# A change to a kernel

A Trainium2 kernel in raw Bass for eight cores. Each change is traced through the code before it is run; then its result is given, and at the end why.

## The inputs

From the reference program:

~~~python
kernel_name = 'mk_seq_postln_d1_jaxref_1024_76fb9e'
def setup_inputs(seed: int = 0):
    np.random.seed(seed)
    _w = jnp.asarray
    def _L0_attn_setup():
        import jax, jax.numpy as jnp
        import numpy as np
        N_HEADS = 16
        ROPE_BASE = 10000.0
        def _rope_tables(seq_len, d_head, dtype):
            inv_freq = 1.0 / ROPE_BASE ** (jnp.arange(0, d_head, 2, dtype=jnp.float32) / d_head)
            t = jnp.arange(seq_len, dtype=jnp.float32)
            freqs = t[:, None] * inv_freq[None, :]
            return (jnp.cos(freqs).astype(dtype), jnp.sin(freqs).astype(dtype))
        def _apply_rope(x, cos, sin):
            half = x.shape[-1] // 2
            x1, x2 = (x[..., :half], x[..., half:])
            return jnp.concatenate([x1 * cos - x2 * sin, x2 * cos + x1 * sin], axis=-1)
        key = jax.random.key(seed)
        k1, k2, k3 = jax.random.split(key, 3)
        d_model = 1024
        x = jax.random.normal(k1, (2, 2048, d_model), dtype=jnp.float32)
        w_qkv = jax.random.normal(k2, (d_model, 3 * d_model), dtype=jnp.float32) * d_model ** (-0.5)
        w_out = jax.random.normal(k3, (d_model, d_model), dtype=jnp.float32) * d_model ** (-0.5)
        return {'x': x, 'w_qkv': w_qkv, 'w_out': w_out}
    _L0_attn_in = _L0_attn_setup()
    def _L0_ffn_setup():
        import jax, jax.numpy as jnp
        import numpy as np
        HIDDEN = 1024
        INNER = 4096
        def _weight_quant(w):
            scale = 1.0 / jnp.clip(jnp.mean(jnp.abs(w)), 1e-05)
            wq = jnp.clip(jnp.round(w * scale), -1.0, 1.0) / scale
            return w + jax.lax.stop_gradient(wq - w)
        def _act_quant(x):
            scale = 127.0 / jnp.clip(jnp.max(jnp.abs(x), axis=-1, keepdims=True), 1e-05)
            xq = jnp.clip(jnp.round(x * scale), -128.0, 127.0) / scale
            return x + jax.lax.stop_gradient(xq - x)
        def _bitlinear(x, w):
            return jnp.einsum('bsi,oi->bso', _act_quant(x), _weight_quant(w))
        key = jax.random.key(seed)
        k0, k1, k2, k3 = jax.random.split(key, 4)
        x = jax.random.normal(k0, (4, 2048, HIDDEN), dtype=jnp.float32)
        w_gate = jax.random.normal(k1, (INNER, HIDDEN), dtype=jnp.float32) / np.sqrt(HIDDEN)
        w_up = jax.random.normal(k2, (INNER, HIDDEN), dtype=jnp.float32) / np.sqrt(HIDDEN)
        w_down = jax.random.normal(k3, (HIDDEN, INNER), dtype=jnp.float32) / np.sqrt(INNER)
        return {'x': x, 'w_gate': w_gate, 'w_up': w_up, 'w_down': w_down}
    _L0_ffn_in = _L0_ffn_setup()
    _d = {
        "L0_attn_x": _L0_attn_in["x"],
        "L0_attn_w_qkv": _L0_attn_in["w_qkv"],
        "L0_attn_w_out": _L0_attn_in["w_out"],
        "L0_ffn_w_gate": _L0_ffn_in["w_gate"],
        "L0_ffn_w_up": _L0_ffn_in["w_up"],
        "L0_ffn_w_down": _L0_ffn_in["w_down"],
    }
    _x0 = _d["L0_attn_x"]
    _d["L0_attn_x"] = jax.random.normal(jax.random.fold_in(jax.random.key(seed), 1), (8, 2048, 1024), dtype=_x0.dtype)
    del _x0
    return _d
~~~

## The kernel

This version passes the check below. Parts that the changes do not touch are left out, as marked.

~~~python
import contextlib
import numpy as np
import ml_dtypes
import concourse.bass as bass
import concourse.mybir as mybir
from concourse.bass_utils import run_bass_kernel_spmd
F32 = mybir.dt.float32
F16 = mybir.dt.float16
BF16 = mybir.dt.bfloat16
FP8 = mybir.dt.float8e4
AF = mybir.ActivationFunctionType
ALU = mybir.AluOpType
AXX = mybir.AxisListType.X
S = 2048
D = 1024
H = 16
DH = 64
NP = 8
INNER = 4096
NT = 16
NW = INNER * D
CSTAB = 25.0
UN = 2048
INV2PI = float(np.float32(1.0 / (2.0 * np.pi)))
TPI_HI = float(np.float32(2.0 * np.pi))
TPI_LO = float(np.float32(2.0 * np.pi - np.float64(np.float32(2.0 * np.pi))))
PI_CL = float(np.nextafter(np.float32(np.pi), np.float32(0.0)))
# ... lines 28 to 30 left out
CONST_VALS = [0.0, -CSTAB, 1e-5, RND16, -RND16]
NCST = 16
SB0 = 16512
SBEND = 229368
class Waits:
    def __init__(self, e):
        self.e = e
        self.passed = {}
    def fresh(self, s, v):
        if v <= self.passed.get(s.name, 0):
            return False
        self.passed[s.name] = v
        return True
    def wait_ge(self, s, v):
        if self.fresh(s, v):
            self.e.wait_ge(s, v)
    def on(self, ins, s, v):
        if self.fresh(s, v):
            ins.wait_op(s, v, "sem-ge")
        return ins
# ... lines 51 to 72 left out
    def at(self, table, k):
        return table.get(k, ())
NK = 4
NR = 7
NE = 5
NDIAG = 3
STEPS = [(c, j, kc) for c in range(NP) for j in range(4) for kc in range(4 * j + 3)]
NSTEP = len(STEPS)
NIT = NSTEP // 2 + 1
NFILL = 64 * (NP - 1)
NPRE = 15
def plan_phase1():
    P = Plan()
# ... lines 86 to 96 left out
    for c in range(7):
        if c + 2 < 8:
            k = next(k for k in range(len(rest)) if rest[k][0] != "B" or rest[k][2] < 16 - NK)
            seq += rest[:k] + [("qk", c + 2)]
            seq += rest[k:per]
# ... lines 102 to 104 left out
    def kept(u):
        return u[0] == "B" and u[2] >= 16 - NK
# ... lines 107 to 111 left out
    def top_up(i):
        if len(P.slot) < len(loads):
            P.slot.append(i)
            P.ord.append(uses[i])
            uses[i] += 1
            return [("load", len(P.slot) - 1)]
        return []
# ... lines 119 to 125 left out
    def put(table, k, v):
        table.setdefault(k, []).append(v)
    def after(n, fn):
        later.append((clock[0] + n, fn))
    def tick():
        clock[0] += 1
        due = [f for d, f in later if d <= clock[0]]
        later[:] = [(d, f) for d, f in later if d > clock[0]]
        for f in due:
            f()
        return clock[0]
    roped = set()
    def rope(c, w):
        def fin():
            put(P.rope, clock[0], (c, w))
            roped.add((c, w))
        def swap(half):
            put(P.swap, clock[0], (c, w, half))
            if half:
                after(11 if c else 5, fin)
        after(1 if c == 0 else 2, lambda: swap(0))
        after(1 if c == 0 else 3, lambda: swap(1))
    thr_due = []
    thr_done = set()
    def put_sp(jobs):
        for job in jobs:
            put(P.sp, clock[0], job)
    P.terns = []
    P.hold = {}
    def item():
        u = seq.pop(0)
        k = clock[0]
        if kept(u):
            L = P.load_of[("A", u[1], u[2])]
        else:
            L = taken[0]
# ... lines 162 to 165 left out
        if u[0] == "qk":
            after(2, lambda: put_sp(top_up(i)))
        elif u[0] == "A":
            if u[2] < 16 - NK or u[1] == 2:
                after(2, lambda: put_sp(top_up(i)))
            if u[2] == 15:
# ... lines 172 to 176 left out
            def store():
                put_sp([("tern", n)])
                put_sp(top_up(i))
# ... lines 180 to 198 left out
    got = 0.0
    rate = len(seq) / float(NSTEP - 52)
    early = {"tg": 0, "tu": 0, "wo": 0, "in": 0}
    nwo = [0]
    c = 0
    aoput = set()
    def last_pair():
# ... lines 206 to 216 left out
            def put_wo(q):
                put(P.wo, clock[0], q)
                nwo[0] += 1
                i = P.slot[P.load_of[("wo", q)]]
                if i < 4:
                    put_sp([("tu", i)])
            for q in range(4):
                after(1 + q, lambda q=q: put_wo(q))
        if early["wo"] and not early["in"] and nwo[0] == 4 and 4 * (NP - 1) in aoput:
# ... lines 226 to 238 left out
            after(n + 10, lambda: put(P.norm1b, clock[0], 1))
    for it in range(NIT):
        s = 2 * it
        pf0 = done_f
        pre = []
        pthr = []
        if s < NSTEP:
            c, j, kc = STEPS[s]
            if j == 0 and kc == 0:
                while not all((c, w) in roped for w in range(2)):
# ... lines 249 to 255 left out
        for q in (s - 2, s - 1):
            if 0 <= q < NSTEP and STEPS[q][2] == 4 * STEPS[q][1] + 2:
                n = 4 * STEPS[q][0] + STEPS[q][1]
                def norm(n=n):
                    put(P.norm, clock[0], n)
                    after(2, lambda: (put_sp([("ao", n)]), aoput.add(n)))
                lead = 4 if STEPS[q][0] < NP - 1 else 2
                if STEPS[q][2] == 4 * STEPS[q][1] + 2:
                    after(lead, norm)
        f0 = done_f
        thr = []
        if s < NSTEP:
            share += 5.4 if c == 0 else 3.56
            while done_f < NFILL and share >= 1:
# ... lines 270 to 301 left out
def build_program():
    nc = bass.Bass("TRN2", target_bir_lowering=False)
    d_x = nc.dram_tensor("x", [S, D], F32, kind="ExternalInput").ap()
    d_xu = nc.dram_tensor("xu", [8, 128, UN], F32, kind="ExternalInput").ap()
    d_wqk = nc.dram_tensor("wqk", [8, 128, UN], F32, kind="ExternalInput").ap()
    d_wv = nc.dram_tensor("wv", [4, 128, UN], F32, kind="ExternalInput").ap()
    d_wo = nc.dram_tensor("wo", [4, 128, UN], F32, kind="ExternalInput").ap()
    d_wg = nc.dram_tensor("wg", [16, 128, UN], F32, kind="ExternalInput").ap()
    d_wu = nc.dram_tensor("wu", [16, 128, UN], F32, kind="ExternalInput").ap()
    d_wd = nc.dram_tensor("wd", [16, 128, UN], F32, kind="ExternalInput").ap()
    d_cst = nc.dram_tensor("cst", [128, NCST], F32, kind="ExternalInput").ap()
    d_pos = nc.dram_tensor("pos", [128, 512], F32, kind="ExternalInput").ap()
    d_ones = nc.dram_tensor("ones", [128, 128], F32, kind="ExternalInput").ap()
    d_out = nc.dram_tensor("out", [S, D], F32, kind="ExternalOutput").ap()
    d_tern = [nc.dram_tensor(f"tern{m}", [128, 16 * UN], FP8, kind="Internal").ap()
              for m in range(2)]
    d_aor = nc.dram_tensor("aor", [NP, 128, S], BF16, kind="Internal").ap()
    d_hq = nc.dram_tensor("hqs", [NT, 128, INNER], F16, kind="Internal").ap()
    d_y1 = nc.dram_tensor("y1s", [NT, 128, D], F32, kind="Internal").ap()
    d_tab = nc.dram_tensor("tab", [3, 32, S], BF16, kind="Internal").ap()
    P = plan_phase1()
    es = contextlib.ExitStack()
    with es:
        def sem(name):
            return es.enter_context(nc.semaphore(name))
        def sems(name, n):
            return [sem(f"{name}{i}") for i in range(n)]
        place = {"n": 0}
        def at(name, off, shape, dt):
            place["n"] += 1
            size = int(np.prod(shape[1:])) * mybir.dt.size(dt)
            assert SB0 + off + size <= SBEND, (off, shape)
            t = nc.alloc_sbuf_tensor_at(f"{name}_{place['n']}", [shape[0], int(np.prod(shape[1:]))],
                                        dt, offset=SB0 + off)
            v = t[:]
            if len(shape) == 3:
                v = v.rearrange("p (a b) -> p a b", a=shape[1])
            if len(shape) == 4:
                v = v.rearrange("p (a b c) -> p a b c", a=shape[1], b=shape[2])
            return v
        K = 1024
        cst = at("cst", 0, [128, NCST], F32)
        ones = at("ones", 320, [128, 128], F32)
        part = at("part", 832, [128, 3, 16], F32)
        wsc = at("wsc", 1024, [128, 16], F32)
        tiny = at("tiny", 1088, [128, 64], F32)
        dsc = at("dsc", 64, [128, NT], F32)
        st2 = at("st2", 128, [128, 40], F32)
        st = at("st", 1344, [128, 180], F32)
        onesb = at("onesb", 2080, [128, 32], BF16)
        O = 2208
        o_xT = O
        o_V = o_xT + 32 * K
        o_QK = o_V + 32 * K
        o_cs = o_QK + 24 * K
        o_E = o_cs + 8 * K
        o_LR = o_E + 10 * K
        o_ao = o_LR + 8 * K
        o_wqk = o_ao + 2 * K
        o_swp = o_wqk + 8 * K
        o_pb = o_swp + 8 * K
        o_ring = o_pb + 16 * K
        xT = at("xT", o_xT, [128, 8, S], BF16)
        V = at("V", o_V, [128, NT, H * DH], BF16)
        QK = [[at("QK", o_QK + (2 * b + w) * 4 * K, [128, S], BF16) for w in range(2)] for b in range(3)]
        cosT = at("cosT", o_cs, [128, S], BF16)
        sinT = at("sinT", o_cs + 4 * K, [128, S], BF16)
        EZ = at("E", o_E, [128, 6, 1024], BF16)
        E = [EZ[:, i, :].rearrange("p (a b) -> p a b", a=2) for i in range(5)]
        Lb = [at("Lb", o_E + (12 + i) * K, [128, 256], F32) for i in range(2)]
        Rb = [at("Rb", o_E + (14 + i) * K, [128, 256], F32) for i in range(2)]
        ao = [at("ao", o_ao + i * K, [128, 512], BF16) for i in range(2)]
        wqk = [at("wqk", o_wqk + i * 4 * K, [128, 8, 256], BF16) for i in range(2)]
        swp = [at("swp", o_swp + i * 4 * K, [128, S], BF16) for i in range(2)]
        wv = at("wv", o_pb, [128, 8, 1024], BF16)
        cmp_ = [at("cmp", o_pb + i * 4 * K, [128, UN], FP8) for i in range(2)]
        f8o = [at("f8o", o_pb + 8 * K + i * 2 * K, [128, UN], FP8) for i in range(4)]
        ring = [at("ring", o_ring + i * 8 * K, [128, UN], F32) for i in range(NR)]
        tb = [at("tb", o_E + i * 2 * K, [128, 512], F32) for i in range(8)]
        tbb = [at("tbb", o_E + (16 + i) * K, [128, 512], BF16) for i in range(3)]
        TG = at("TG", o_xT, [128, 8, 4096], FP8)
        TD = at("TD", o_V, [128, 32, 1024], FP8)
        TU = at("TU", o_ring, [128, 8, 4096], FP8)
        wo = at("wo", o_wqk, [128, 8, 1024], BF16)
        h = at("h", o_QK, [128, 8, 512], F32)
        y2 = at("y2", o_QK + 16 * K, [128, 1024], F32)
        xqT = [at("xqT", o_cs + i * 2 * K, [128, 8, 128], BF16) for i in range(2)]
        sg = [at("sg", o_cs + 4 * K + i * K, [128, 512], BF16) for i in range(2)]
        hq = at("hq", o_E, [128, 8, 512], F16)
        hqT = at("hqT", o_LR, [128, 32, 128], BF16)
        y1 = [at("y1", o_pb + i * 4 * K, [128, 1024], F32) for i in range(2)]
        yr = [at("yr", o_pb + (2 + i) * 4 * K, [128, 1024], F32) for i in range(2)]
        o_tail = o_ring + 32 * K
        xt = [at("xt", o_tail + i * 8 * K, [128, 1024], F32) for i in range(2)]
        aot = [at("aot", o_tail + 4 * K + i * 8 * K, [128, 8, 128], BF16) for i in range(2)]
        xq = at("xq", o_tail + 6 * K, [128, 1024], F16)
        xraw = at("xraw", o_tail + 14 * K, [128, 8, 128], F16)
        hraw = at("hraw", o_tail + 16 * K, [128, 32, 128], F16)
        dstg = [at("dstg", o_tail + 16 * K, [128, UN], F32), at("dstg", o_LR, [128, UN], F32)]
        dcmp = [at("dcmp", o_QK + 16 * K + i * 2 * K, [128, UN], FP8) for i in range(2)]
        def banks(name, n=1):
            return es.enter_context(nc.psum_tensor(name, [128, n * 512], F32))[:]
        SCB = [banks(f"sc_{i}", 2) for i in range(2)]
        AV = [banks(f"av_{i}") for i in range(2)]
        SU = banks("su")
        PJ = banks("pj")
        SC = [b.rearrange("p (a b) -> p a b", a=2) for b in SCB]
        VB = [SCB[i // 2][:, (i % 2) * 512:(i % 2 + 1) * 512] for i in range(4)]
        G = [SCB[0][:, i * 512:(i + 1) * 512] for i in range(2)]
        U = [SCB[1][:, i * 512:(i + 1) * 512] for i in range(2)]
        OP = PJ
        def c_(i):
            return cst[:, i:i + 1]
        for i, v in enumerate(CONST_VALS):
            nc.const_aps.register(F32, v, c_(3 + i))
        s_cst = sem("cst_in")
        s_pos = sem("pos_in")
        s_one = sem("ones_in")
        s_ring = sems("ring_in", NR)
        s_rfree = sems("ring_taken", NR)
        s_arg = sem("sin_arg")
        s_sin = sem("sin_done")
        s_cos = sem("cos_done")
        s_tabw = sem("tab_out")
        s_tabr = sem("tab_back")
        s_init = sem("pool_init")
        s_v = sem("v_group")
        s_vc = sem("v_copied")
        s_pj = sem("proj_group")
        s_qk = sem("proj_copied")
        s_sw = sems("swap_in", 2)
        s_rope = sem("roped")
        s_sc = sem("scored")
        s_exp = sem("exped")
        s_mask = sem("masked")
        s_at = sem("attended")
        s_ln = sem("sums_read")
        s_rb = sem("inverse")
        s_ao = sem("ao_ready")
        s_aost = sems("ao_stored", 2)
        s_tern = sem("tern_unit")
        s_ts = sems("tern_stored", 4)
        s_psum = sem("abs_total")
        s_mn = sem("mean_mm")
        s_me = sem("mean_read")
        s_thr = sem("threshold")
        s_dch = sem("dve_step")
        s_ach = sem("act_step")
        s_wo = sem("wo_cast")
        s_w = sems("w_in", 8)
        s_aoin = sems("aot_in", 2)
        s_xin = sems("xt_in", 2)
        s_op = sem("op_done")
        s_opr = sem("op_read")
        s_st1 = sem("stats1")
        s_rs1 = sem("rstd1")
        s_y1 = sem("y1_ready")
        s_x1 = sem("xscale_ready")
        s_y1st = sems("y1_stored", 2)
        s_xq = sem("xq_ready")
        s_xr = sem("x_turned")
        s_xT = sem("xqT_ready")
        s_g = sem("gate_chunk")
        s_sg = sem("silu_done")
        s_u = sem("up_chunk")
        s_h = sem("h_chunk")
        s_gs = sem("gscale_ready")
        s_hs = sem("hscale_ready")
# ... lines 470 to 484 left out
        NV = 32
        LASTAT = NSTEP
        gmean, umean, dmean = wsc[:, 2:3], wsc[:, 6:7], wsc[:, 10:11]
        def ring_full(L):
            return s_ring[P.slot[L]], 16 * (P.ord[L] + 1)
        def ring_used(L):
            return s_rfree[P.slot[L]], P.ord[L] + 1
        def L_x(nb, hf):
            return P.load_of[("x", 2 * nb + hf)]
        def parts_of(s):
            c, j, kc = STEPS[s]
            if kc == 4 * j + 2:
                return [(kc, 256, 0), (kc + 1, 384, 256)]
            lo = max(0, kc - 4 * j) * 128
            return [(kc, lo, lo)]
        diag = [s for s in range(NSTEP) if STEPS[s][2] >= 4 * STEPS[s][1]]
        diag_no = {s: i + 1 for i, s in enumerate(diag)}
        def is_last(q):
            return STEPS[q][2] == 4 * STEPS[q][1] + 2
        def block_of(q):
            return 4 * STEPS[q][0] + STEPS[q][1]
        block_end = {block_of(q): q for q in range(NSTEP) if is_last(q)}
        def group_of(p):
            if p < 8:
                return 0, 1 - p % 2, p // 2, p % 2
            q = p - 8
            return 1 + q // 8, 1 - q % 8 // 4, q % 4, 0
        def p_rope(c, w):
            return 8 * c + (7 - w if c == 0 else 7 - 4 * w)
        def col(t, i):
            k = (t % 5) * 36 + i
            return st[:, k:k + 1]
        def cols(t, i, n):
            k = (t % 5) * 36 + i
            return st[:, k:k + n]
        def cols2(t, i, n):
            k = (t % 2) * 20 + i
            return st2[:, k:k + n]
        def half(ap, hf):
            return ap[:, hf * 512:(hf + 1) * 512]
        LAGD = 4
        block = es.enter_context(nc.Block())
        @block.tensor
        def _(e):
            sy = Waits(e)
            def proj_mm(c, w, nb, bank, kc, a, z):
                return e.matmul(bank[a:z, :], wqk[c % 2][:, kc, w * 128 + a:w * 128 + z],
                                xT[:, kc, nb * 512:(nb + 1) * 512], start=(kc == 0), stop=(kc == 7))
            def proj_first(p):
                c, w, nb, b = group_of(p)
                sy.wait_ge(*ring_used(P.load_of[("qk", c)]))
                sy.wait_ge(*ring_used(L_x(nb, 0)))
                sy.wait_ge(*ring_used(L_x(nb, 1)))
                if p == 8:
                    sy.wait_ge(s_qk, 7)
                elif p > 8:
                    sy.wait_ge(s_qk, p)
                elif p >= 2:
                    sy.wait_ge(s_qk, p - 1)
            for g in range(NV):
                if g in (0, 8, 16):
                    for p in {0: (0, 1), 8: (2, 3), 16: (4, 5, 6, 7)}[g]:
                        c, w, nb, b = group_of(p)
                        proj_first(p)
                        for kc in range(8):
                            ins = proj_mm(c, w, nb, (PJ, SU)[b], kc, 0, 128)
                        ins.then_inc(s_pj, 1)
                nb, hf, tq = g // 8, g % 8 // 4, 4 * (g // 8) + g % 4
# ... lines 553 to 562 left out
            def scores(s):
                c, j, kc = STEPS[s]
                Q, Kt = QK[c % 3]
                sy.wait_ge(s_rope, 2 * c + 2)
                if s < 2:
                    sy.wait_ge(s_vc, 30 + 2 * s)
                else:
                    sy.wait_ge(s_exp, s - 1)
                for k, lo, a in parts_of(s):
                    for hh in range(2):
                        p0 = hh * 64
                        ins = e.matmul(SC[s % 2][:, hh, a:a + 512 - lo],
                                       Kt[p0:p0 + 64, k * 128:(k + 1) * 128],
                                       Q[p0:p0 + 64, j * 512 + lo:(j + 1) * 512], start=True, stop=True)
                ins.then_inc(s_sc, 1)
            def attend(q, what):
                c, j, kc = STEPS[q]
                n = block_of(q)
                if what == 0:
                    if q in diag_no:
                        sy.wait_ge(s_mask, diag_no[q])
                    else:
                        sy.wait_ge(s_exp, q + 1)
                    for k, _lo, _a in parts_of(q):
                        sy.wait_ge(s_vc, 8 * (k // 4) + 4 * (c // 4) + k % 4 + 1)
                    sy.wait_ge(s_init, 2)
                    if kc == 0 and n >= 2:
                        sy.wait_ge(s_ao, n - 1)
                elif kc == 0:
                    if n == 0:
                        sy.wait_ge(s_qk, 8)
                    else:
                        sy.wait_ge(s_ln, n)
                for k, lo, at_ in parts_of(q):
                    for d in (range(2) if what == 0 else (0,)):
                        for par in range(2):
                            bs = [b for b in (par, par + 2) if b * 128 >= lo]
                            for hh in range(2 if bs else 0):
                                r = 32 * (2 * par + hh)
                                out = (AV[n % 2][r:r + 32, d * 256:(d + 1) * 256] if what == 0
                                       else SU[r:r + 32, 0:256])
                                src = E[q % NE][:, hh, :]
                                if len(bs) == 2:
                                    out = out.rearrange("p (b i) -> p b i", b=2)
                                    src = src.rearrange("p (b o i) -> p b o i", b=2, o=2)[:, :, par, :]
                                else:
                                    out = out[:, 128 * (bs[0] // 2):128 * (bs[0] // 2) + 128]
                                    a = bs[0] * 128 - lo + at_
                                    src = src[:, a:a + 128]
                                if k == 0 and what == 0 and d == 0:
                                    z = q % NE
                                    out = AV[n % 2][r:r + 32, :].rearrange("p (d b i) -> p d b i", d=2, b=2)
                                    src = EZ[:, z:6:5 - z, hh * 512:(hh + 1) * 512].rearrange(
                                        "p d (b o i) -> p d b o i", b=2, o=2)[:, :, :, par, :]
                                v = (2 * c + hh) * 64 + d * 32
                                lhs = (V[:, k, v:v + 32], onesb)[what]
                                end = k == 4 * j + 2 + par and (d == 1 or what == 1)
                                ins = e.matmul(out, lhs, src, start=k == 0 and d == 0, stop=end)
                if what == 1:
                    ins.then_inc(s_at, 1)
            def fill(f):
                p, kc = 8 + f // 8, f % 8
                c, w, nb, b = group_of(p)
                if kc == 0:
                    proj_first(p)
                    sy.wait_ge(s_me, means[0])
                proj_mm(c, w, nb, PJ, kc, 0, 64)
                ins = proj_mm(c, w, nb, PJ, kc, 64, 128)
                if kc == 7:
                    ins.then_inc(s_pj, 1)
            def outproj(t, hf, cs):
                if cs[0] == 0:
                    sy.wait_ge(s_aoin[t % 2], 32 * (t // 2 + 1))
                    sy.wait_ge(s_wo, 4)
                    if t or hf:
                        sy.wait_ge(s_opr, 2 * t + hf)
                    else:
                        sy.wait_ge(s_qk, 64)
                        sy.wait_ge(s_me, 3)
                for c in cs:
                    ins = e.matmul(OP, aot[t % 2][:, c, :], wo[:, c, hf * 512:(hf + 1) * 512],
                                   start=(c == 0), stop=(c == 7))
                if cs[-1] == 7:
                    ins.then_inc(s_op, 1)
            means = [0]
            late = []
            for it in range(NIT):
                for f in range(*P.pre_fill[it]):
                    fill(f)
                s = 2 * it
                if s < NSTEP:
                    scores(s)
                    scores(s + 1)
                qs = [q for q in (s - 2, s - 1) if 0 <= q < NSTEP]
                masked = any(q in diag_no for q in qs)
                if masked:
                    for f in range(*P.fill[it]):
                        fill(f)
                for q in qs:
                    attend(q, 0)
                for q in late + qs:
                    if q != qs[-1] or STEPS[q][2]:
                        attend(q, 1)
                late = [q for q in qs[-1:] if STEPS[q][2] == 0]
                if not masked:
                    for f in range(*P.fill[it]):
                        fill(f)
                for m in P.thr[it]:
                    sy.wait_ge(s_psum, m + 1)
                    sy.wait_ge(s_one, 16)
                    sy.wait_ge(s_qk, 8 + P.fill[it][1] // 8)
                    e.matmul(PJ[:, 0:1], ones, tiny[:, m:m + 1], start=True, stop=True).then_inc(s_mn, 1)
                    means[0] = m + 1
                for k in P.slots[it]:
                    for t, hf, a in P.at(P.op, k):
                        outproj(t, hf, range(4 * a, 4 * a + 4))
            def gate_up(t, n):
                i = 8 * t + n
                for what in range(2):
                    bank, W = ((G, TG), (U, TU))[what]
                    sy.wait_ge(s_xT, t + 1)
                    sy.wait_ge(s_w[4 * what + n // 2], 16)
                    if i < 2:
                        sy.wait_ge(s_exp, NSTEP - 1 + what)
                    elif what == 0:
                        sy.wait_ge(s_sg, i - 1)
                    else:
                        sy.wait_ge(s_h, i - 1)
                    for kc in range(8):
                        ins = e.matmul(bank[n % 2], xqT[t % 2][:, kc, :], W[:, n, kc * 512:(kc + 1) * 512],
                                       start=(kc == 0), stop=(kc == 7))
                    ins.then_inc((s_g, s_u)[what], 1)
            def down(t, dst, last):
                order = [(kc, hf) for kc in range(32) for hf in range(2)]
                if last:
                    order = [(kc, hf) for hf in range(2) for kc in range(32)]
                for kc, hf in order:
                    if kc == 0:
                        if t == 0:
                            sy.wait_ge(s_ao, 32)
                        elif t < NT - LAGD:
                            sy.wait_ge(s_ev, 2 * (t - 1) + hf + 1)
                        elif t == NT - LAGD:
                            sy.wait_ge(s_sg, 8 * NT)
                        else:
# ... lines 708 to 714 left out
                    if kc % 8 == 7 and hf == 1:
                        ins.then_inc(s_dn, 1)
                    elif kc == 31:
                        ins.then_inc(s_dh, 1)
            for t in range(NT + LAGD):
# ... lines 720 to 732 left out
        def _(e):
# ... lines 734 to 736 left out
            on(e.activation(tbb[0], tb[7], AF.Sin), s_arg, 1).then_inc(s_sin, 1)
            e.activation(tbb[1], tb[7], AF.Sin, scale=-1.0).then_inc(s_sin, 1)
            e.activation(tb[1], tb[7], AF.Sin, scale=0.5).then_inc(s_sin, 1)
            def cast(dst, L):
                on(e.activation(dst, ring[P.slot[L]].rearrange("p (a b) -> p a b", a=dst.shape[1]), AF.Copy),
                   *ring_full(L)).then_inc(s_rfree[P.slot[L]], 1)
# ... lines 743 to 746 left out
            def proj_copy(p):
                c, w, nb, b = group_of(p)
                if c >= 3:
                    sy.wait_ge(s_sc, 36 * (c - 2))
                on(e.activation(QK[c % 3][w][:, nb * 512:(nb + 1) * 512], (PJ, SU)[b], AF.Copy),
                   s_pj, p + 1).then_inc(s_qk, 1)
            for g in range(NV):
                if g in (0, 8, 16):
                    for p in {0: (0, 1), 8: (2, 3), 16: (4, 5, 6, 7)}[g]:
                        proj_copy(p)
                hf, tq = g % 8 // 4, 4 * (g // 8) + g % 4
                on(e.activation(V[:, tq, hf * 512:(hf + 1) * 512], VB[g % 4], AF.Copy),
                   s_v, g + 1).then_inc(s_vc, 1)
            def rstd_early(t):
                step[0] += 1
                on(e.activation(col(t, 14), col(t, 13), AF.Ln, bias=1e-5), s_st1, t + 1).then_inc(s_ach, 1)
                on(e.activation(col(t, 15), col(t, 14), AF.Exp, scale=-0.5), s_ach, step[0]).then_inc(s_rs1, 1)
            def xquant(t):
                if t == 0:
                    sy.wait_ge(s_wo, 4)
                else:
                    sy.wait_ge(s_xr, 16 * t)
                on(e.activation(xq, y1[t % 2], AF.Identity, bias=RND16, scale=col(t, 18)),
                   s_x1, t + 1).then_inc(s_xq, 1)
            for it in range(NIT):
                for f in range(*P.pre_fill[it]):
                    if f % 8 == 7:
                        proj_copy(8 + f // 8)
                for s in (2 * it, 2 * it + 1):
                    if s >= NSTEP:
                        continue
                    if s == 0:
                        sy.wait_ge(s_tabw, 192)
                    ps = parts_of(s)
                    a, z = ps[0][2], ps[-1][2] + 512 - ps[-1][1]
                    on(e.activation(E[s % NE][:, :, a:z], SC[s % 2][:, :, a:z], AF.Exp, bias=-CSTAB, scale=0.125),
                       s_sc, s + 1).then_inc(s_exp, 1)
                for q in (2 * it - 2, 2 * it - 1):
                    if 0 <= q < NSTEP and is_last(q):
                        n = block_of(q)
                        on(e.activation(Lb[n % 2], SU[:, 0:256], AF.Ln), s_at, q + 1).then_inc(s_ln, 1)
                        if n >= 2:
                            sy.wait_ge(s_ao, n - 1)
                        on(e.activation(Rb[n % 2], Lb[n % 2], AF.Exp, scale=-1.0), s_ln, n + 1).then_inc(s_rb, 1)
                for f in range(*P.fill[it]):
                    if f % 8 == 7:
                        proj_copy(8 + f // 8)
                for k in P.slots[it] + (P.tail if it == NIT - 1 else []):
                    for t in P.at(P.norm1a, k):
                        rstd_early(t)
                    for t in P.at(P.norm1b, k):
                        xquant(t)
            def silu(t, n):
                i = 8 * t + n
                sy.wait_ge(s_gs, t + 1)
                if i >= 2:
                    sy.wait_ge(s_h, i - 1)
                on(e.activation(sg[n % 2], G[n % 2], AF.Silu, scale=col(t, 19)), s_g, i + 1).then_inc(s_sg, 1)
            def hquant(t, gs):
                for g in gs:
                    for n in (2 * g, 2 * g + 1):
                        sy.wait_ge(s_hs, t + 1)
                        if t:
                            sy.wait_ge(s_hst[g], 16 * t)
                        e.activation(hq[:, n, :], h[:, n, :], AF.Identity, bias=RND16,
                                     scale=col(t, 32)).then_inc(s_hq, 1)
            def root1(t):
                on(e.activation(col(t, 14), col(t, 13), AF.Sqrt, bias=1e-5), s_st1, t + 1).then_inc(s_rs1, 1)
            def root2(t):
                on(e.activation(cols2(t, 14, 1), cols2(t, 13, 1), AF.Sqrt, bias=1e-5),
                   s_st2, t + 1).then_inc(s_rt2, 1)
            for t in range(NT + LAGD):
                td = t - LAGD
                if t < NT:
# ... lines 821 to 837 left out
        def _(e):
# ... lines 839 to 841 left out
            def link(ins):
                ch[0] += 1
                return ins.then_inc(s_dch, 1)
            def chained(ins):
                return on(ins, s_dch, ch[0])
# ... lines 847 to 857 left out
            def cast(dst, L):
                on(e.tensor_copy(dst, ring[P.slot[L]].rearrange("p (a b) -> p a b", a=dst.shape[1])),
                   *ring_full(L)).then_inc(s_rfree[P.slot[L]], 1)
# ... lines 861 to 892 left out
                if x >= 2:
                    sy.wait_ge(s_tern, x - 1)
                on(e.tensor_scalar(cmp_[x % 2], ring[i], wsc[:, m * 4:m * 4 + 1], F8_STEP, ALU.mult, ALU.min,
                                   saturate=False), *ring_full(L)).then_inc(s_rfree[i], 1)
                if x >= 4:
                    sy.wait_ge(s_ts[x % 4], 16 * (x // 4))
                on(e.tensor_scalar(f8o[x % 4], cmp_[x % 2], -F8_STEP, 1.0 / F8_STEP, ALU.max, ALU.mult,
                                   saturate=False), *ring_used(L)).then_inc(s_tern, 1)
            def threshold(m):
                on(e.tensor_reduce(tiny[:, m:m + 1], part[:, m, :], AXX, ALU.add), *lastsum[m]).then_inc(s_psum, 1)
                on(e.tensor_scalar(wsc[:, m * 4 + 2:m * 4 + 3], PJ[:, 0:1], 1.0 / NW, 1e-5, ALU.mult, ALU.max),
                   s_mn, m + 1).then_inc(s_me, 1)
                link(on(e.reciprocal(tiny[:, 8 + m:9 + m], wsc[:, m * 4 + 2:m * 4 + 3]), s_me, m + 1))
                chained(e.tensor_scalar(wsc[:, m * 4:m * 4 + 1], tiny[:, 8 + m:9 + m], F8_STEP, None,
                                        ALU.mult)).then_inc(s_thr, 1)
            def rope(c, w):
                X, W = QK[c % 3][w], swp[w]
                sy.wait_ge(s_tabr, 128)
                on(e.tensor_tensor(W, W, sinT, ALU.mult), s_sw[w], 64 * (c + 1))
                link(e.tensor_tensor(X, X, cosT, ALU.mult))
                chained(e.tensor_tensor(X, X, W, ALU.add)).then_inc(s_rope, 1)
            def norm(n):
                p = n % 2
                if n < 2:
                    sy.wait_ge(s_tabw, 192)
                else:
                    sy.wait_ge(s_aost[p], 16 * (n // 2))
                on(e.tensor_tensor(ao[p].rearrange("p (d q) -> p d q", d=2),
                                   AV[p].rearrange("p (d q) -> p d q", d=2),
                                   Rb[p].unsqueeze(1).broadcast_to([128, 2, 256]), ALU.mult),
                   s_rb, n + 1).then_inc(s_ao, 1)
            def put_wo(q):
                L = P.load_of[("wo", q)]
                sy.wait_ge(s_pj, 64)
                sy.wait_ge(s_rope, 16)
                on(e.tensor_copy(wo[:, 2 * q:2 * q + 2, :], ring[P.slot[L]].rearrange("p (a b) -> p a b", a=2)),
                   *ring_full(L)).then_inc(s_wo, 1)
            def opadd(t, hf):
                y = half(y1[t % 2], hf)
                sy.wait_ge(s_xin[t % 2], 16 * (t // 2 + 1))
                if t < 2:
                    sy.wait_ge(s_tern, 32)
                else:
                    sy.wait_ge(s_y1st[t % 2], 16 * (t // 2))
                    sy.wait_ge(s_xq, t - 1)
                on(e.tensor_tensor(y, OP, half(xt[t % 2], hf), ALU.add), s_op, 2 * t + hf + 1).then_inc(s_opr, 1)
                link(on(e.bn_stats(cols(t, 6 * hf, 6), y), s_opr, 2 * t + hf + 1))
                if hf == 1:
                    chained(e.bn_aggr(cols(t, 12, 2), cols(t, 0, 12))).then_inc(s_st1, 1)
            def scale1(t):
                y = y1[t % 2]
                on(e.tensor_scalar(y, y, col(t, 12), col(t, 15), ALU.subtract, ALU.mult),
                   *((s_rs1, t + 1) if t < 2 else (s_dch, inverse_at[t]))).then_inc(s_y1, 1)
                link(on(e.tensor_reduce(col(t, 16), y, AXX, ALU.max, apply_absolute_value=True), s_y1, t + 1))
                link(chained(e.tensor_scalar(col(t, 17), col(t, 16), 1e-5, 1.0 / 127.0, ALU.max, ALU.mult)))
                chained(e.reciprocal(col(t, 18), col(t, 17))).then_inc(s_x1, 1)
                e.tensor_tensor(col(t, 19), col(t, 17), gmean, ALU.mult)
                e.tensor_tensor(col(t, 20), col(t, 17), umean, ALU.mult).then_inc(s_gs, 1)
            def rstd(t):
                link(on(e.reciprocal(col(t, 15), col(t, 14)), s_rs1, t + 1))
                inverse_at[t] = ch[0]
            def xconv(t):
                if t >= 2:
                    sy.wait_ge(s_u, 8 * (t - 1))
                on(e.tensor_scalar(xqT[t % 2].rearrange("p a b -> p (a b)"), xraw.rearrange("p a b -> p (a b)"),
                                   -RND16, None, ALU.add), s_xr, 16 * (t + 1)).then_inc(s_xT, 1)
            def run_slot(k):
                for c, w in P.at(P.rope, k):
                    rope(c, w)
                for n in P.at(P.norm, k):
                    norm(n)
                for q in P.at(P.wo, k):
                    put_wo(q)
                for t, hf, a in P.at(P.op, k):
                    if a == 1:
                        opadd(t, hf)
                for t in P.at(P.norm1a, k):
                    scale1(t)
                for t in P.at(P.xconv, k):
                    xconv(t)
                for u, L in P.at(P.bg, k):
                    unit(u, L)
            for k in range(1, NV + 1):
                run_slot(k)
            for it in range(NIT):
                for m in P.thr[it]:
                    threshold(m)
                for k in P.slots[it]:
                    run_slot(k)
            for k in P.tail:
                run_slot(k)
            def dunit(i, first):
                k = i % 2
                if first:
                    if i >= 2:
                        sy.wait_ge(s_td, i - 1)
                    on(e.tensor_scalar(dcmp[k], dstg[k], wsc[:, 8:9], F8_STEP, ALU.mult, ALU.min, saturate=False),
                       s_ds[k], 16 * (i // 2 + 1)).then_inc(s_dc, 1)
                else:
                    sy.wait_ge(s_at, NSTEP)
                    on(e.tensor_scalar(TD[:, 2 * i:2 * i + 2, :].rearrange("p a b -> p (a b)"), dcmp[k],
                                       -F8_STEP, 1.0 / F8_STEP, ALU.max, ALU.mult, saturate=False),
                       s_dc, i + 1).then_inc(s_td, 1)
            def hchunk(t, n):
                i = 8 * t + n
                sy.wait_ge(s_sg, i + 1)
                if t:
                    sy.wait_ge(s_hq, 8 * (t - 1) + n + 1)
                on(e.tensor_tensor(h[:, n, :], U[n % 2], sg[n % 2], ALU.mult), s_u, i + 1).then_inc(s_h, 1)
                link(on(e.tensor_reduce(col(t, 21 + n), h[:, n, :], AXX, ALU.max, apply_absolute_value=True),
                        s_h, i + 1))
            def hscale(t):
                link(chained(e.tensor_reduce(col(t, 29), cols(t, 21, 8), AXX, ALU.max)))
                sy.wait_ge(s_gs, t + 1)
                link(chained(e.tensor_scalar(col(t, 30), col(t, 29), col(t, 20), 1e-5, ALU.mult, ALU.max)))
                link(chained(e.reciprocal(col(t, 31), col(t, 30))))
                chained(e.tensor_scalar(col(t, 32), col(t, 31), col(t, 20), 127.0, ALU.mult,
                                        ALU.mult)).then_inc(s_hs, 1)
                link(e.tensor_scalar(dsc[:, t:t + 1], col(t, 30), dmean, 1.0 / 127.0, ALU.mult, ALU.mult))
            def hconv(t, g):
                if t:
                    sy.wait_ge(s_dn, 4 * (t - 1) + g + 1)
                on(e.tensor_scalar(hqT[:, g * 8:(g + 1) * 8, :].rearrange("p a b -> p (a b)"),
                                   hraw[:, g * 8:(g + 1) * 8, :].rearrange("p a b -> p (a b)"), -RND16, None,
                                   ALU.add), s_hr[g], 16 * (t + 1)).then_inc(s_hT, 1)
            def evac(t, src):
                sy.wait_ge(s_yr[t % 2], 16 * (t // 2 + 1))
                if t:
                    sy.wait_ge(s_ot, 32 * t)
                for hf in range(2):
                    on(e.scalar_tensor_tensor(half(y2, hf), src[hf], dsc[:, t:t + 1], half(yr[t % 2], hf),
                                              ALU.mult, ALU.add),
                       *((s_dh, t + 1) if hf == 0 else (s_dn, 4 * t + 4))).then_inc(s_ev, 1)
                    link(on(e.bn_stats(cols2(t, 6 * hf, 6), half(y2, hf)), s_ev, 2 * t + hf + 1))
                chained(e.bn_aggr(cols2(t, 12, 2), cols2(t, 0, 12))).then_inc(s_st2, 1)
            def norm2(t):
                link(on(e.reciprocal(cols2(t, 15, 1), cols2(t, 14, 1)), s_rt2, t + 1))
                for hf in range(2):
                    chained(e.tensor_scalar(half(y2, hf), half(y2, hf), cols2(t, 12, 1), cols2(t, 15, 1),
                                            ALU.subtract, ALU.mult)).then_inc(s_o, 1)
# ... lines 1033 to 1066 left out
        def _(e):
# ... lines 1068 to 1079 left out
            def swap(c, w, hh):
                sy.wait_ge(s_qk, p_rope(c, w) + 1)
                if c:
                    sy.wait_ge(s_rope, 2 * (c - 1) + 2 - w)
                for b in (2 * hh, 2 * hh + 1):
                    o = b ^ 1
                    e.dma_start(out=swp[w][b * 32:(b + 1) * 32, :],
                                in_=QK[c % 3][w][o * 32:(o + 1) * 32, :]).then_inc(s_sw[w], 16)
# ... lines 1088 to 1091 left out
            e.memset(EZ[:, 5, :], 0.0).then_inc(s_init, 1)
            for it in range(NIT):
                for s in (2 * it, 2 * it + 1):
                    if s not in diag_no:
                        continue
                    lo = parts_of(s)[0][1]
                    if is_last(s):
                        tri = E[s % NE].rearrange("p a (b q) -> p a b q", q=256)[:, :, :, 0:128]
                        pat = [[0, 2], [0, 2], [1, 128]]
# ... lines 1101 to 1103 left out
                    on(e.affine_select(tri, tri, pat, ALU.is_ge, 0.0, base=0, channel_multiplier=-1),
                       s_exp, s + 1).then_inc(s_mask, 1)
                for k in P.slots[it]:
                    for c, w, hh in P.at(P.swap, k):
                        swap(c, w, hh)
        @block.sync
        def _(e):
# ... lines 1111 to 1114 left out
            def load(L):
                i = P.slot[L]
                u = P.loads[L]
                src = {"qk": d_wqk, "x": d_xu, "v": d_wv, "wo": d_wo}.get(u[0])
                src = src[u[1]] if u[0] != "A" and u[0] != "B" else (d_wg, d_wu, d_wd)[u[1]][u[2]]
                if P.ord[L]:
                    sy.wait_ge(s_rfree[i], P.ord[L])
                e.dma_start(out=ring[i], in_=src).then_inc(s_ring[i], 16)
            def tern(x):
                m, n = P.terns[x]
                sy.wait_ge(s_tern, x + 1)
                e.dma_start(out=d_tern[m][:, n * UN:(n + 1) * UN], in_=f8o[x % 4]).then_inc(s_ts[x % 4], 16)
            def store_ao(n):
                c, j = n // 4, n % 4
                sy.wait_ge(s_ao, n + 1)
                e.dma_start(out=d_aor[c][:, j * 512:(j + 1) * 512], in_=ao[n % 2]).then_inc(s_aost[n % 2], 16)
            def load_w(m, q):
# ... lines 1132 to 1135 left out
                else:
                    L = max(x for x in range(len(P.slot)) if P.slot[x] == q)
# ... lines 1138 to 1144 left out
            def load_tile(t):
                p = t % 2
                r, q0 = 64 * (t % 2), t // 4 * 512 + t % 4 // 2 * 128
                if t < 2:
                    sy.wait_ge(s_wo, 4)
                    for i in (4, 5, 6):
                        L = max(x for x in range(len(P.slot)) if P.slot[x] == i)
# ... lines 1152 to 1164 left out
            def store_y1(t):
                sy.wait_ge(s_y1, t + 1)
                e.dma_start(out=d_y1[t], in_=y1[t % 2]).then_inc(s_y1st[t % 2], 16)
            def turn_x(t):
                sy.wait_ge(s_xq, t + 1)
                if t:
                    sy.wait_ge(s_xT, t)
                e.dma_start_transpose(out=xraw, in_=xq).then_inc(s_xr, 16)
            def run_slot(k):
                for job in P.at(P.sp, k):
                    if job[0] == "load":
                        load(job[1])
                    elif job[0] == "tern":
                        tern(job[1])
                    elif job[0] == "ao":
                        store_ao(job[1])
                    elif job[0] == "tg":
                        load_w(0, job[1])
                    elif job[0] == "tu":
                        load_w(1, job[1])
                    elif job[0] == "tile":
                        load_tile(job[1])
                for t, hf, a in P.at(P.op, k):
                    if (hf, a) == (1, 1):
                        load_tile(t + 2)
                for t in P.at(P.norm1a, k):
                    store_y1(t)
                for t in P.at(P.norm1b, k):
                    turn_x(t)
            for _kind, L in P.sp_pro:
                load(L)
            for k in range(1, NV + 1):
                run_slot(k)
            for it in range(NIT):
                for k in P.slots[it]:
                    run_slot(k)
            for k in P.tail:
                run_slot(k)
            def dload(i):
                if i >= 2:
                    sy.wait_ge(s_dc, i - 1)
                elif i == 1:
                    sy.wait_ge(s_ao, 32)
                else:
                    sy.wait_ge(s_wo, 4)
                e.dma_start(out=dstg[i % 2], in_=d_wd[i]).then_inc(s_ds[i % 2], 16)
            def store_hq(t, g):
                sy.wait_ge(s_hq, 8 * t + 2 * g + 2)
                e.dma_start(out=d_hq[t][:, g * 1024:(g + 1) * 1024],
                            in_=hq[:, 2 * g:2 * g + 2, :].rearrange("p a b -> p (a b)")).then_inc(s_hst[g], 16)
            def turn_h(t, g):
                sy.wait_ge(s_hst[g], 16 * (t + 1))
                if t:
                    sy.wait_ge(s_hT, 4 * (t - 1) + g + 1)
                else:
                    sy.wait_ge(s_dc, 15)
                e.dma_start_transpose(out=hraw[:, g * 8:(g + 1) * 8, :],
                                      in_=d_hq[t][:, g * 1024:(g + 1) * 1024]).then_inc(s_hr[g], 16)
            def load_yr(t):
                sy.wait_ge(s_y1st[t % 2], 16 * (t // 2 + 1))
                if t >= 2:
                    sy.wait_ge(s_ev, 2 * (t - 2) + 2)
                e.dma_start(out=yr[t % 2], in_=d_y1[t]).then_inc(s_yr[t % 2], 16)
            def store_out(t):
                for hf in range(2):
                    sy.wait_ge(s_o, 2 * t + hf + 1)
                    e.dma_start(out=d_out[t * 128:(t + 1) * 128, hf * 512:(hf + 1) * 512],
                                in_=half(y2, hf)).then_inc(s_ot, 16)
# ... lines 1233 to 1271 left out
def _units(w, cols):
    kk, nn = w.shape
    per = UN // cols
    a = w.reshape(kk // 128 // per, per, 128, nn // cols, cols)
    a = a.transpose(3, 0, 2, 1, 4).reshape(-1, 128, UN)
    return np.ascontiguousarray(a)
def kernel(L0_attn_x, L0_attn_w_qkv, L0_attn_w_out, L0_ffn_w_gate, L0_ffn_w_up,
# ... lines 1279 to 1295 left out
    fr = np.tile(if64, 4)
# ... lines 1297 to 1316 left out
~~~

## The check

Each version is built for the chip and then run in the instruction-level simulator with its race detector on. The run must end, and the outputs must be finite and agree with the reference within bounds. A version can fail by a data race, a semaphore race, a deadlock, NaN or inf, wrong values, a read of memory that it has not written, or a refusal by the build. The simulator fills memory that was never written with NaN and refuses most reads of bytes that still belong to an earlier tile. The race detector takes semaphore waits and drains, with what follows from them, as order. Queue order serves between TensorE's matmuls and transposes, except in the row-tile case below; on another engine it does not order a compute instruction's write after an earlier compute instruction's read, whatever the distance. It also counts as data races, when nothing orders them, two engines on one PSUM bank and 32-partition quadrant, reads included; two matmuls from different row tiles of one tiling mode into one bank and quadrant; and two Pool instructions in which different Q7 cores both read or both write the same 16 partitions, the cores being counted from each operand's start partition. A wait on an engine's compute instruction covers its earlier compute instructions. Most reads of SBUF or PSUM bytes last written under another tensor's name are refused, padding included.

## Change 1, to the kernel above

~~~diff
--- before.py
+++ after.py
@@ -368,7 +368,6 @@
         sinT = at("sinT", o_cs + 4 * K, [128, S], BF16)
         EZ = at("E", o_E, [128, 6, 1024], BF16)
         E = [EZ[:, i, :].rearrange("p (a b) -> p a b", a=2) for i in range(5)]
-        Lb = [at("Lb", o_E + (12 + i) * K, [128, 256], F32) for i in range(2)]
         Rb = [at("Rb", o_E + (14 + i) * K, [128, 256], F32) for i in range(2)]
         ao = [at("ao", o_ao + i * K, [128, 512], BF16) for i in range(2)]
         wqk = [at("wqk", o_wqk + i * 4 * K, [128, 8, 256], BF16) for i in range(2)]
@@ -435,8 +434,7 @@
         s_exp = sem("exped")
         s_mask = sem("masked")
         s_at = sem("attended")
-        s_ln = sem("sums_read")
-        s_rb = sem("inverse")
+        s_ln = sem("inverse")
         s_ao = sem("ao_ready")
         s_aost = sems("ao_stored", 2)
         s_tern = sem("tern_unit")
@@ -781,13 +779,6 @@
                     a, z = ps[0][2], ps[-1][2] + 512 - ps[-1][1]
                     on(e.activation(E[s % NE][:, :, a:z], SC[s % 2][:, :, a:z], AF.Exp, bias=-CSTAB, scale=0.125),
                        s_sc, s + 1).then_inc(s_exp, 1)
-                for q in (2 * it - 2, 2 * it - 1):
-                    if 0 <= q < NSTEP and is_last(q):
-                        n = block_of(q)
-                        on(e.activation(Lb[n % 2], SU[:, 0:256], AF.Ln), s_at, q + 1).then_inc(s_ln, 1)
-                        if n >= 2:
-                            sy.wait_ge(s_ao, n - 1)
-                        on(e.activation(Rb[n % 2], Lb[n % 2], AF.Exp, scale=-1.0), s_ln, n + 1).then_inc(s_rb, 1)
                 for f in range(*P.fill[it]):
                     if f % 8 == 7:
                         proj_copy(8 + f // 8)
@@ -920,7 +911,11 @@
                 on(e.tensor_tensor(ao[p].rearrange("p (d q) -> p d q", d=2),
                                    AV[p].rearrange("p (d q) -> p d q", d=2),
                                    Rb[p].unsqueeze(1).broadcast_to([128, 2, 256]), ALU.mult),
-                   s_rb, n + 1).then_inc(s_ao, 1)
+                   s_ln, n + 1).then_inc(s_ao, 1)
+            def inverse(n):
+                if n >= 2:
+                    sy.wait_ge(s_ao, n - 1)
+                on(e.reciprocal(Rb[n % 2], SU[:, 0:256]), s_at, block_end[n] + 1).then_inc(s_ln, 1)
             def put_wo(q):
                 L = P.load_of[("wo", q)]
                 sy.wait_ge(s_pj, 64)
@@ -960,6 +955,8 @@
                 for c, w in P.at(P.rope, k):
                     rope(c, w)
                 for n in P.at(P.norm, k):
+                    if n >= 28:
+                        inverse(n)
                     norm(n)
                 for q in P.at(P.wo, k):
                     put_wo(q)
@@ -979,6 +976,9 @@
                     threshold(m)
                 for k in P.slots[it]:
                     run_slot(k)
+                for q in (2 * it - 2, 2 * it - 1):
+                    if 0 <= q < NSTEP and is_last(q) and block_of(q) < 28:
+                        inverse(block_of(q))
             for k in P.tail:
                 run_slot(k)
             def dunit(i, first):
~~~

### Trace

1. Hunks in order.
- `Lb` (two 1 KiB tiles at `o_E + 12K`) goes.
- `s_rb` goes. `s_ln` is renamed "inverse" and is now incremented once per block by another engine.
- ScalarE loses the per-block `Ln` of `SU[:, 0:256]` into `Lb`, the wait on `s_ao`, and the `Exp` into `Rb`.
- `norm` waits for `s_ln >= n + 1` instead of `s_rb`.
- New `inverse(n)` on VectorE: a reciprocal of `SU[:, 0:256]` into `Rb[n % 2]`, behind `s_at >= block_end[n] + 1` and, for n >= 2, `s_ao >= n - 1`.
- `run_slot` calls `inverse(n)` just before `norm(n)` for n >= 28.
- Earlier blocks get it after the slots of iteration `it`, for q in `(2it-2, 2it-1)`.

2. Is the new instruction legal? It has one PSUM input, fp32, and an fp32 SBUF output, with 128 partitions and 256 columns on each side. The Trainium skill's PSUM page lets VectorE read PSUM and allows at most one PSUM tensor input. The reciprocal has one. `norm` still has one PSUM input, `AV`, with `Rb` from SBUF. Legal.

3. Values. `exp(-ln(s))` and `1/s` are the same quantity. The sums come from exponentials shifted by 25, so they are small but positive: each query keeps at least its diagonal key. A sum near 1e-10 has an inverse near 1e10, within fp32. No zero or NaN source appears.

4. Who fills `SU` before the read? `attend(q, 1)` writes rows `r:r+32` for r = 0, 32, 64, 96, and both column halves over a block. `attend(q, 1)` increments `s_at` once for every q, in order: `late + qs` puts the postponed q first, and only a q with kc = 0 is postponed. A block's last step has kc = 4j+2 >= 2, so it is never postponed. Block 0 ends at q = 2, so the wait is `s_at >= 3`. Block 27 ends at q = 251, wait 252. Block 31 ends at 287, wait 288. Each count covers the whole block.

5. Can TensorE touch bank `SU` during the read? The first sum of block n waits `sy.wait_ge(s_ln, n)`. For n = 1 that is inverse(0) complete; for n = 31, inverse(30). Projections use `SU` only for odd p < 8, and block 0 waits `s_qk >= 8`. No bank conflict follows.

6. `Rb` reuse. inverse(2) writes `Rb[0]`, last read by norm(0). The wait `s_ao >= 1` is norm(0)'s increment; in general `s_ao >= n - 1` is norm(n-2). norm(n) then waits `s_ln >= n + 1`, so the same-engine read after write has a semaphore, which the VectorE page says is needed. Closed both ways.

7. Aliases of `Rb` at `o_E + 14K` and `+15K`. `tb[7]` covers exactly those bytes and is read by the Sin activations. inverse(0) waits `s_at`, whose matmuls wait on `s_exp` or on a mask that waits `s_exp`; those exponentials come after the Sins on ScalarE, and the first also waits `s_tabw >= 192`. `dstg[1]` at `o_LR` covers `Rb` later, and `dload(1)` waits `s_ao >= 32`, after norm(31). `EZ` ends at 12 KiB. Closed.

8. Which waits left with ScalarE's block? Could its exponentials now overwrite `E` too early? E[s % 5] was read by attend(s-5). For s = 2it the wait `s_sc >= s + 1` covers TensorE's earlier work. The preceding iteration attended up to 2it-3, with at most the sum of 2it-3 postponed. s-5 = 2it-5 and (s+1)-5 = 2it-4 are both done. The removed waits were not needed here.

9. Deadlock: does VectorE now wait for something TensorE can only do after later VectorE work? The straddle to test is steps 36c+2 (last of block 4c) and 36c+3 (first of 4c+1), both attended in it = 18c+2. `attend(36c+3, 0)` needs `s_ao >= 4c`, which is norm(4c-1), before the sum of 36c+2 is issued. For c < 7 inverse(4c) stands at the end of VectorE's iteration 18c+2, so norm(4c-1) must be earlier. It is planned at it = 18c with lead 4, counted in clock slots. The number of slots per iteration is in left-out planner lines. Two per iteration would place it in iteration 18c+1. One per iteration would place it in 18c+3 and hang; four or more after the planning point would place norm before its own inverse. `rate = len(seq) / float(NSTEP - 52)` is per step, which suggests one slot per step, two per iteration. The printed lines show no failure.

10. The lead-2 blocks. With two slots, norm(28) falls inside iteration 128, before that iteration's end; hence `inverse(n)` directly ahead of it. It waits for TensorE's attend of 254 in iteration 128. attend(255, 0) there needs norm(27), planned at 126 with lead 4, so in 127. Block 29 ends at 261 in it = 131, and `attend(262, 1)` in 132 needs inverse(29), run in 131. In `run_slot` the norm precedes `opadd`, so a wait on `s_op` does not stand in front of it within the slot. Block 31 ends in it = 144, with its norm there or in `P.tail`.

11. Thresholds: VectorE's `threshold(m)` waits `s_mn`, issued by TensorE after the attends of the same iteration. Those attends need only inverses from earlier iterations, and the current inverse comes after the threshold. No cycle. The postponed sum of 36c+3 runs in 18c+3 and needs inverse(4c), issued at the end of 18c+2.

12. Weighing. Memory order, counts and operand rules close on printed lines. The riskiest new access is the VectorE read of `SU`, closed by `sy.wait_ge(s_ln, n)` and `s_at, block_end[n] + 1`. What remains is slot spacing in the left-out planner, where a hang is possible but the printed leads fit two slots per iteration. The forecast is a pass, with deadlock as the alternative.

Verdict before the run: it passes the check (chance of passing: 79 in 100).

### Result

The version passed the check. It also gave the right result on a Trainium2 chip.

## Why change 1 passed

A near version failed with a data race:

~~~text
PsumBankConflict: PSUM bank conflict (core 0): DVE READ(su) and the earlier PE WRITE(su) both use PSUM bank 6, partitions 0-31, and nothing orders them: the earlier instruction is PE instruction #445 and engine DVE is only synchronized with PE instructions through #416.
Prior Instruction I-634 :  PE Matmult out=[dt.float32@su_set+256:[[512, 32], [1, 256]]] in=[dt.bfloat16@E_20_62_set:[[6144, 128], [256, 2], [1, 128]], dt.bfloat16@onesb_9_51_set:[[32, 128], [1, 32]]] start_tensor_calc=False stop_tensor_calc=False tile_size=(128, 32) tile_position=(0, 0) 
[cut]
~~~

From that version to this one (the hunks that bear on the fault; 4 others are left out):

~~~diff
--- before.py
+++ after.py
@@ -405,5 +405,4 @@
         SU = banks("su")
         PJ = banks("pj")
-        SUH = [SU[:, i * 256:(i + 1) * 256] for i in range(2)]
         SC = [b.rearrange("p (a b) -> p a b", a=2) for b in SCB]
         VB = [SCB[i // 2][:, (i % 2) * 512:(i % 2 + 1) * 512] for i in range(4)]
@@ -591,6 +590,6 @@
                     if n == 0:
                         sy.wait_ge(s_qk, 8)
-                    elif n >= 2:
-                        sy.wait_ge(s_ln, n - 1)
+                    else:
+                        sy.wait_ge(s_ln, n)
                 for k, lo, at_ in parts_of(q):
                     for d in (range(2) if what == 0 else (0,)):
@@ -600,5 +599,5 @@
                                 r = 32 * (2 * par + hh)
                                 out = (AV[n % 2][r:r + 32, d * 256:(d + 1) * 256] if what == 0
-                                       else SUH[n % 2][r:r + 32, :])
+                                       else SU[r:r + 32, 0:256])
                                 src = E[q % NE][:, hh, :]
                                 if len(bs) == 2:
@@ -914,5 +916,5 @@
                 if n >= 2:
                     sy.wait_ge(s_ao, n - 1)
-                on(e.reciprocal(Rb[n % 2], SUH[n % 2]), s_at, block_end[n] + 1).then_inc(s_ln, 1)
+                on(e.reciprocal(Rb[n % 2], SU[:, 0:256]), s_at, block_end[n] + 1).then_inc(s_ln, 1)
             def put_wo(q):
                 L = P.load_of[("wo", q)]
~~~

The place most easily broken is the new VectorE read of bank `SU` in `inverse`, because TensorE goes on to the next block's sums. The rule comes from the check and from the Trainium skill's PSUM page: two engines collide per bank and 32-partition quadrant, even at disjoint columns. Here the first sum of block n waits `sy.wait_ge(s_ln, n)`, so block 1 waits for `inverse(0)`. In the other direction, `s_at, block_end[n] + 1` orders the read after the whole block.

The near version split one bank into `SUH` halves and waited only `elif n >= 2: sy.wait_ge(s_ln, n - 1)`. Block 1 therefore had no wait on `inverse(0)`. The message's write is at `su+256`, the odd half, partitions 0-31, from E slot 0 with start False. That fits q = 5, k = 2. Count on from #416 as the last sum of q = 2: the printed loop issues 4 score matmuls, 8 + 8 value matmuls of q = 4 and 5, the 4 postponed sums of q = 3 and 4 sums of q = 4, and then q = 5's first sum is #445. Sums of q = 3 issued before the scores would give the same number. `inverse(0)` waits `s_at >= 3`, which is #416. The message does not number the read; by this count it is very likely `inverse(0)`. Other columns did not help, since the bank is the same.

The trace in hindsight. The forecast was right. Step 5 decided it: `sy.wait_ge(s_ln, n)` holds block n's sums until inverse(n-1). Step 4's waits recount: blocks 0, 27 and 31 end at q = 2, 251 and 287, so 3, 252 and 288. No conclusion of the trace is false, but step 11's "issued at the end of 18c+2" holds only for c < 7: `inverse(28)` stands in a slot, directly ahead of `norm(28)`, as step 10 says. Steps 9 and 10 rested on slot spacing in left-out planner lines; two slots per iteration was a guess, and the pass shows that the actual plan does not hang. Step 9 did not trace the other mid-pair straddle, 36c+20 with 36c+21; its `s_ao >= 4c + 2` needs norm(4c+1), whose block ended at 36c+9. Step 3's claim about values is borne out by the right result on the chip.

To carry over. When a PSUM read moves to another engine, check that the next writer of the whole bank and quadrant waits for that read; giving reader and writer separate column halves of the bank does not replace the wait.
